# A change to a kernel

A Trainium2 kernel in Tile for eight cores. Each change is traced through the code before it is run; then its result is given, and at the end why.

## The inputs

From the reference program:

~~~python
kernel_name = 'mk_seq_preln_d2_jaxref_r8_d6b3ec'
~~~

The reference program's inputs, by name, type and shape, before any split over the cores:

~~~text
L0_attn_x: bfloat16 [2, 1024, 128]
L0_attn_Wq: bfloat16 [16, 64, 128]
L0_attn_bq: bfloat16 [16, 64]
L0_attn_Wk: bfloat16 [16, 64, 128]
L0_attn_bk: bfloat16 [16, 64]
L0_attn_Wv: bfloat16 [16, 64, 128]
L0_attn_bv: bfloat16 [16, 64]
L0_attn_proj: bfloat16 [1024, 128]
L0_ffn_W: bfloat16 [128, 128]
L0_ffn_Wp: bfloat16 [32, 128]
L0_ffn_bp: bfloat16 [32]
L0_ffn_sim: bfloat16 [32, 4]
L0_ffn_temp: bfloat16 [1]
L0_ffn_Wd0: bfloat16 [1, 128]
L0_ffn_Wu0: bfloat16 [128, 1]
L0_ffn_Wd1: bfloat16 [2, 128]
L0_ffn_Wu1: bfloat16 [128, 2]
L0_ffn_Wd2: bfloat16 [4, 128]
L0_ffn_Wu2: bfloat16 [128, 4]
L0_ffn_Wd3: bfloat16 [8, 128]
L0_ffn_Wu3: bfloat16 [128, 8]
L1_attn_W_k: bfloat16 [128, 128]
L1_attn_W_v: bfloat16 [128, 128]
L1_attn_W_o: bfloat16 [128, 128]
L1_ffn_Wr1: bfloat16 [128, 32]
L1_ffn_br1: bfloat16 [32]
L1_ffn_Wr2: bfloat16 [32, 8]
L1_ffn_br2: bfloat16 [8]
L1_ffn_Ws1: bfloat16 [128, 512]
L1_ffn_bs1: bfloat16 [512]
L1_ffn_Ws2: bfloat16 [512, 128]
L1_ffn_bs2: bfloat16 [128]
L1_ffn_We1: bfloat16 [8, 128, 512]
L1_ffn_be1: bfloat16 [8, 512]
L1_ffn_We2: bfloat16 [8, 512, 128]
L1_ffn_be2: bfloat16 [8, 128]
~~~

## The kernel

This version passes the check below. Parts that the changes do not touch are left out, as marked.

~~~python
import numpy as np
from contextlib import ExitStack
import concourse.bass as bass
from concourse import mybir
from concourse.masks import make_identity
F32 = mybir.dt.float32
BF16 = mybir.dt.bfloat16
F16 = mybir.dt.float16
ACTF = mybir.ActivationFunctionType
ALU = mybir.AluOpType
AX = mybir.AxisListType
EPS = 1e-5
GROUPS = [list(range(8))]
def input_shard_spec():
    heads = ("core_b", "hbm")
    return {
        "L0_attn_x": ("core_a", None, None),
        "L0_attn_Wq": (heads, None, None),
        "L0_attn_Wk": (heads, None, None),
        "L0_attn_Wv": (heads, None, None),
        "L0_attn_bq": (heads, None),
        "L0_attn_bv": (heads, None),
    }
class _Once:
    def __init__(self, pool):
        self.pool, self.tiles = pool, {}
    def tile(self, shape, dt, name):
        if name not in self.tiles:
            self.tiles[name] = self.pool.tile(shape, dt, name=name)
        return self.tiles[name]
def kernel(tc, ins, outs):
    with ExitStack() as ctx:
        _kernel(ctx, tc, ins, outs)
def _kernel(ctx, tc, ins, outs):
    nc = tc.nc
    out = outs[0]
    sb = _Once(ctx.enter_context(tc.tile_pool(name="sb", bufs=1)))
    psS = ctx.enter_context(tc.tile_pool(name="psS", bufs=2, space=bass.MemoryType.PSUM))
    psZ = ctx.enter_context(tc.tile_pool(name="psZ", bufs=1, space=bass.MemoryType.PSUM))
    psM = ctx.enter_context(tc.tile_pool(name="psM", bufs=2, space=bass.MemoryType.PSUM))
    pP = ctx.enter_context(tc.tile_pool(name="pP", bufs=6))
    nc.scalar.preload_act_table_set("natural_log_exp_and_others")
    def after(inst, earlier):
        tc.add_manual_dep(inst.ins, earlier.ins.name,
                          mybir.DependencyInfo(mybir.DependencyClass.NoSync, mybir.DependencyReason.DATA), reason="order")
    def sps(shape, dt=F32):
        return psS.tile(shape, dt, name="s_ps", tag="s")
    def mps(shape, dt=F32):
        return psM.tile(shape, dt, name="m_ps", tag="m")
    x = ins["L0_attn_x"]
    xb = sb.tile([128, 8, 128], BF16, name="xb")
# ... lines 52 to 54 left out
    pj = sb.tile([128, 16, 128], BF16, name="pj")
    wqkv = sb.tile([128, 3, 2, 128], BF16, name="wqkv")
    for i, nme in enumerate(("Wq", "Wk", "Wv")):
        nc.sync.dma_start(out=wqkv[:, i], in_=ins["L0_attn_" + nme][:, :, :].rearrange("(a two) d e -> (two d) a e", two=2))
    bqT = sb.tile([128, 2], BF16, name="bqT")
    with nc.allow_non_contiguous_dma(reason="small"):
        nc.sync.dma_start(out=bqT[:], in_=ins["L0_attn_bq"][:, :].rearrange("(a two) d -> (two d) a", two=2))
    bvT = sb.tile([128, 2], BF16, name="bvT")
# ... lines 63 to 65 left out
    wb1 = sb.tile([128, 128], BF16, name="wb1")
    nc.sync.dma_start(out=wb1[:], in_=ins["L0_ffn_W"][:, :])
    wb2 = sb.tile([64, 128], BF16, name="wb2")
    wu = sb.tile([128, 32], BF16, name="wu")
# ... lines 70 to 72 left out
    ident = sb.tile([128, 128], BF16, name="ident")
    make_identity(nc, ident[:])
    nmask = sb.tile([128, 128], BF16, name="nmask")
# ... lines 76 to 78 left out
    identh = sb.tile([128, 128], F16, name="identh")
    nc.gpsimd.tensor_copy(out=identh[:], in_=ident[:])
    sim = sb.tile([32, 4], BF16, name="sim")
    bp = sb.tile([32, 1], BF16, name="bp")
    temp = sb.tile([32, 1], BF16, name="temp")
    bpb = sb.tile([128, 32], BF16, name="bpb")
# ... lines 85 to 91 left out
        with nc.allow_non_contiguous_dma(reason="small"):
            nc.sync.dma_start(out=wu[:, 8 * g:8 * g + r], in_=ins[f"L0_ffn_Wu{g}"][:, :])
    for r in range(2):
        nc.sync.dma_start(out=pj[64 * r:64 * r + 64], in_=ins["L0_attn_proj"][:, :].rearrange("(j d) e -> d j e", d=64))
    xo = sb.tile([128, 2, 128], BF16, name="xo")
    xov = x[0, bass.ds((pid_sp % 4) * 256, 256), :].rearrange("(h u) d -> h u d", h=4)
    for j in range(2):
        for a in range(2):
            nc.sync.dma_start(out=xo[64 * j + 32 * a:64 * j + 32 * a + 32, :, :],
                              in_=xov[2 * a + j].rearrange("(k u) d -> u k d", k=2))
    wc = sb.tile([128, 3, 128], BF16, name="wc")
    for i, nme in enumerate(("L1_attn_W_k", "L1_attn_W_v", "L1_attn_W_o")):
        nc.sync.dma_start(out=wc[:, i, :], in_=ins[nme][:, :])
    wkc = sb.tile([16, 128], BF16, name="wkc")
    nc.sync.dma_start(out=wkc[:], in_=ins["L1_attn_W_k"][bass.ds(pid_sp * 16, 16), :])
    w1 = sb.tile([128, 9, 512], BF16, name="w1")
    w1b = sb.tile([128, 9, 512], BF16, name="w1b")
    w2 = sb.tile([128, 9, 4, 128], BF16, name="w2")
    nc.sync.dma_start(out=w1[:, 0:8, :], in_=ins["L1_ffn_We1"][:, :, :].rearrange("e c i -> c e i"))
    nc.sync.dma_start(out=w1[:, 8, :], in_=ins["L1_ffn_Ws1"][:, :])
    nc.sync.dma_start(out=w1b[:, 0:8, :], in_=ins["L1_ffn_We1"][:, 127, :].partition_broadcast(128))
    nc.sync.dma_start(out=w1b[:, 8, :], in_=ins["L1_ffn_Ws1"][127, :].partition_broadcast(128))
    wr1 = sb.tile([128, 32], BF16, name="wr1")
    wr1b = sb.tile([128, 32], BF16, name="wr1b")
    nc.sync.dma_start(out=wr1[:], in_=ins["L1_ffn_Wr1"][:, :])
    nc.sync.dma_start(out=wr1b[:], in_=ins["L1_ffn_Wr1"][127, :].partition_broadcast(128))
    wr2 = sb.tile([33, 8], BF16, name="wr2")
    nc.sync.dma_start(out=wr2[0:32, :], in_=ins["L1_ffn_Wr2"][:, :])
    nc.sync.dma_start(out=wr2[32:33, :], in_=ins["L1_ffn_br2"][:].unsqueeze(0))
    b2 = sb.tile([9, 128], BF16, name="b2")
    nc.sync.dma_start(out=b2[0:8, :], in_=ins["L1_ffn_be2"][:, :])
    nc.sync.dma_start(out=b2[8:9, :], in_=ins["L1_ffn_bs2"][:].unsqueeze(0))
    nc.sync.dma_start(out=w2[:, 0:8, :, :], in_=ins["L1_ffn_We2"][:, :, :].rearrange("e (p k) c -> p e k c", k=4))
    nc.sync.dma_start(out=w2[:, 8, :, :], in_=ins["L1_ffn_Ws2"][:, :].rearrange("(p k) c -> p k c", k=4))
    mhalf = sb.tile([128, 1], F32, name="mhalf")
    nc.vector.memset(mhalf[:], -0.5)
    epsc = sb.tile([128, 1], F32, name="epsc")
    nc.vector.memset(epsc[:], EPS)
    V = sb.tile([128, 8, 4, 65], F16, name="V")
    nc.gpsimd.memset(V[:, :, :, 64:65], 1.0)
    bdm = sb.tile([128, 128], BF16, name="bdm")
    nc.gpsimd.memset(bdm[:], 1.0)
    bdv = bdm[:].rearrange("p (b k) -> p b k", k=8)
    nc.gpsimd.affine_select(out=bdv, in_=bdv, pattern=[[-8, 16], [0, 8]], compare_op=ALU.is_ge,
                            fill=0.0, base=0, channel_multiplier=1)
    nc.gpsimd.affine_select(out=bdv, in_=bdv, pattern=[[8, 16], [0, 8]], compare_op=ALU.is_ge,
                            fill=0.0, base=7, channel_multiplier=-1)
    ones32 = sb.tile([32, 32], F32, name="ones32")
    nc.gpsimd.memset(ones32[:], 1.0)
    KA = sb.tile([128, 32, 32], BF16, name="KA")
    QA = sb.tile([128, 32, 32], BF16, name="QA")
    KT = sb.tile([128, 1024], BF16, name="KT")
    QTz = [sb.tile([128, 1024], BF16, name=f"QTz{g}") for g in range(4)]
    nc.gpsimd.memset(KA[:], 0.0)
    nc.gpsimd.memset(KA[:, :, 10:12], 1.0)
    nc.gpsimd.memset(QA[:], 0.0)
    nc.gpsimd.memset(QA[:, :, 8:10], 1.0)
    for g in range(4):
        nc.gpsimd.memset(QTz[g][:], 0.0)
    perm = sb.tile([128, 2, 256], F32, name="perm")
    nc.gpsimd.memset(perm[:], 0.0)
    permv = perm[:].rearrange("p k (a j u) -> p k j a u", a=2, j=2)
    for j in range(2):
        for k in range(2):
            nc.gpsimd.tensor_copy(out=permv[:, k, j, :, 32 * k:32 * k + 32],
                                  in_=ident[:, 64 * j:64 * j + 64].rearrange("p (a u) -> p a u", a=2))
    def rstd_act(rs, var):
        nc.scalar.activation(rs, var, ACTF.Ln, bias=epsc[:])
        return nc.scalar.activation(rs, rs, ACTF.Exp, scale=-0.5)
    rs_exp = [None, None]
    xn = sb.tile([128, 8, 128], F16, name="xn")
    xnT = sb.tile([128, 1024], F16, name="xnT")
    A16 = sb.tile([128, 2, 2, 128], F16, name="A16")
    cb = sb.tile([128, 2, 2], F32, name="cb")
    wvT = sb.tile([128, 256], BF16, name="wvT")
    qT = [sb.tile([128, 1024], F16, name=f"qT{h}") for h in range(4)]
    x1 = [sb.tile([128, 128], F32, name=f"x1_{k}") for k in range(2)]
    zn = [sb.tile([128, 8, 2, 64], F16, name=f"zn{a}") for a in range(2)]
    bvf = sb.tile([128, 2], F32, name="bvf")
    nc.gpsimd.tensor_copy(out=bvf[:], in_=bvT[:])
    zs2 = [sb.tile([128, n], F16, name=f"zs{m}") for m, n in enumerate((1024, 1024))]
    dens = sb.tile([128, 4, 8], F32, name="dens")
    warm = sb.tile([128, 512], BF16, name="warm")
    nc.vector.memset(warm[:], 0.0)
    w_ps = psZ.tile([128, 512], F32, name="w_ps", tag="z1")
    for _ in range(9):
        nc.tensor.matmul(w_ps[:], lhsT=warm[:, 0:128], rhs=warm[:], start=True, stop=True)
    xT0 = [None]
    def a_ln(q):
        st = sb.tile([128, 4, 6], F32, name=f"stA{q}")
        mv = sb.tile([128, 4, 2], F32, name=f"mvA{q}")
        rs = sb.tile([128, 4], F32, name=f"rsA{q}")
        nm = sb.tile([128, 4], F32, name=f"nmA{q}")
        for k in range(4):
            nc.vector.bn_stats(out=st[:, k, :], in_=xb[:, 4 * q + k, :])
        for k in range(4):
            nc.vector.bn_aggr(out=mv[:, k, :], in_=st[:, k, :])
        rs_exp[q] = rstd_act(rs[:], mv[:, :, 1])
        nm_op = nc.vector.scalar_tensor_tensor(out=nm[:], in0=mv[:, :, 0], scalar=-1.0, in1=rs[:], op0=ALU.mult, op1=ALU.mult)
        if q == 1:
            after(nm_op, xT0[0])
        for k in range(4):
            if k != 3:
                norm[q] = nc.vector.tensor_scalar(out=xn[:, 4 * q + k, :], in0=xb[:, 4 * q + k, :], scalar1=rs[:, k:k + 1],
                                        scalar2=nm[:, k:k + 1], op0=ALU.mult, op1=ALU.add)
            else:
                nc.scalar.activation(xn[:, 4 * q + k, :], xb[:, 4 * q + k, :], ACTF.Identity, scale=rs[:, k:k + 1],
                                     bias=nm[:, k:k + 1])
    norm = [None, None]
    def a_transpose(q):
        t_ps = mps([128, 512], F16)
        for k in range(4):
            nc.tensor.transpose(t_ps[:, 128 * k:128 * (k + 1)], xn[:, 4 * q + k, :], identh[:])
        if q == 0:
            xT0[0] = nc.vector.tensor_copy(out=xnT[:, 0:512], in_=t_ps[:])
        else:
            nc.vector.tensor_copy(out=xnT[:, 512:1024], in_=t_ps[:])
    def a_weights():
        a_ps = [sps([128, 256]) for _ in range(2)]
        for j in range(2):
            r = slice(64 * j, 64 * j + 64)
            for a in range(2):
                nc.tensor.matmul(a_ps[j][:, 128 * a:128 * a + 128], lhsT=wqkv[r, 0, a, :], rhs=wqkv[r, 1, a, :],
                                 start=True, stop=True)
            after(nc.scalar.copy(out=A16[:, j].rearrange("p a f -> p (a f)"), in_=a_ps[j][:]), rs_exp[0])
        c_ps = [mps([128, 2]) for _ in range(2)]
        for j in range(2):
            r = slice(64 * j, 64 * j + 64)
            for a in range(2):
                nc.tensor.matmul(c_ps[j][:, a:a + 1], lhsT=wqkv[r, 1, a, :], rhs=bqT[r, a:a + 1], start=True, stop=True)
            nc.scalar.copy(out=cb[:, j], in_=c_ps[j][:])
    def a_wv():
        wv_ps = mps([128, 256], BF16)
        for a in range(2):
            nc.tensor.transpose(wv_ps[:, 128 * a:128 * a + 128], wqkv[:, 2, a, :], ident[:])
        nc.vector.tensor_copy(out=wvT[:], in_=wv_ps[:])
    def make_q(h, o, act):
        q_ps = psZ.tile([128, 512], F32, name="q_ps", tag="z1") if h == 1 and o == 0 else mps([128, 512])
        sl = slice(512 * o, 512 * o + 512)
        nc.tensor.matmul(q_ps[:], lhsT=A16[:, h % 2, h // 2, :], rhs=xnT[:, sl], start=True, stop=True)
        c = cb[:, h % 2, h // 2:h // 2 + 1]
        if act:
            nc.scalar.activation(qT[h][:, sl], q_ps[:], ACTF.Identity, bias=c)
        else:
            nc.vector.tensor_scalar(out=qT[h][:, sl], in0=q_ps[:], scalar1=c, scalar2=None, op0=ALU.add)
    def make_v(k2):
        v_ps = mps([128, 2, 256])
        for o in range(2):
            nc.tensor.matmul(v_ps[:, o, :], lhsT=xnT[:, 256 * k2 + 128 * o:256 * k2 + 128 * o + 128], rhs=wvT[:],
                             start=True, stop=True)
        dst = V[:, 2 * k2:2 * k2 + 2, :, 0:64]
        src = v_ps[:].rearrange("p o (h d) -> p o h d", h=4)
        if k2 % 2 == 0:
            nc.scalar.copy(out=dst, in_=src)
        else:
            nc.vector.tensor_copy(out=dst, in_=src)
    NB = [(0, 4), (4, 4)]
    CH = [(0, slice(0, 128)), (1, slice(0, 128))]
    PIECES = [[[(0, 0, 4, 0), (1, 1, 4, 512), (3, 3, 4, 896)], [(2, 2, 4, 0)]],
# ... lines 251 to 253 left out
    identf = sb.tile([128, 128], F32, name="identf")
    mxs = sb.tile([128, 32], F32, name="mxs")
    nmx = sb.tile([32, 128], F32, name="nmx")
    def row_max():
        nc.vector.tensor_copy(out=identf[:], in_=ident[:])
        for h in range(4):
            for blk in range(8):
                s_ps = sps([128, 1024])
                n = 128 * blk + 128
                for o in range(0, n, 512):
                    w = min(512, n - o)
                    nc.tensor.matmul(s_ps[:, o:o + w], lhsT=qT[h][:, 128 * blk:128 * blk + 128], rhs=xnT[:, o:o + w],
                                     start=True, stop=(o + w < n), skip_group_check=True)
                nc.tensor.matmul(s_ps[:, n - 128:n], lhsT=nmask[:], rhs=ident[:], start=False, stop=True, skip_group_check=True)
                nc.vector.tensor_reduce(out=mxs[:, 8 * h + blk:8 * h + blk + 1], in_=s_ps[:, 0:n], axis=AX.X, op=ALU.max)
        t_ps = mps([32, 128])
        nc.tensor.matmul(t_ps[:], lhsT=mxs[:], rhs=identf[:], start=True, stop=True)
        nc.vector.tensor_scalar(out=nmx[:], in0=t_ps[:], scalar1=-1.0, scalar2=None, op0=ALU.mult)
    def scores(h, pieces):
        s_ps = sps([128, 1024])
        for i, lo, hi, o in pieces:
            nc.tensor.matmul(s_ps[:, o:o + 128 * (hi - lo)], lhsT=xnT[:, 128 * i:128 * i + 128],
                             rhs=qT[h][:, 128 * lo:128 * hi], start=True, stop=(i != lo), skip_group_check=True)
            if i == lo:
                nc.tensor.matmul(s_ps[:, o:o + 128], lhsT=ident[:], rhs=nmask[:], start=False, stop=True, skip_group_check=True)
            if safe[0]:
                for blk in range(lo, hi):
                    row = 8 * h + blk
                    nc.tensor.matmul(s_ps[:, o + 128 * (blk - lo):o + 128 * (blk - lo) + 128],
                                     lhsT=identf[0:32, row:row + 1].to_broadcast([32, 128]), rhs=nmx[:],
                                     start=False, stop=True, skip_group_check=True)
        used = max(o + 128 * (hi - lo) for _, lo, hi, o in pieces)
        p_sb = pP.tile([128, 1024], BF16, name="p_sb", tag="p")
        nc.scalar.activation(p_sb[:, 0:used], s_ps[:, 0:used], ACTF.Exp, scale=0.125)
        return p_sb
    def pv(m, h, part, p_sb, z):
        first = part == 0
        b0 = NB[m][0]
        for i, lo, hi, o in PIECES[m][part]:
            for sblk in range(hi - 1, lo - 1, -1):
                nc.tensor.matmul(z[:, sblk - b0, :], lhsT=p_sb[:, o + 128 * (sblk - lo):o + 128 * (sblk - lo) + 128],
                                 rhs=V[:, i, h, :], start=first, stop=False, skip_group_check=True)
                first = False
    def znorm(m, h, z):
        b0, nb = NB[m]
        d = dens[:, h, b0:b0 + nb]
        nc.vector.tensor_copy(out=d, in_=z[:, 0:nb, 64])
        rd = pP.tile([128, 4], F32, name="rd", tag="rd")
        nc.vector.reciprocal(out=rd[:, 0:nb], in_=d)
        nc.vector.tensor_tensor(out=zn[h // 2][:, b0:b0 + nb, h % 2, :], in0=z[:, 0:nb, 0:64],
                                in1=rd[:, 0:nb].unsqueeze(2).to_broadcast([128, nb, 64]), op=ALU.mult)
    zt_mm = [None, None]
    q_mm, qa_done, qt_mm = [None, None], [None, None], [None, None]
    def ztrans(m, a):
        b0, nb = NB[m]
        t_ps = mps([128, 512], F16)
        for k in range(nb):
            zt_mm[m] = nc.tensor.transpose(t_ps[:, 128 * k:128 * k + 128], zn[a][:, b0 + k].rearrange("p j d -> p (j d)"), identh[:])
        w = 128 * nb
        nc.vector.tensor_scalar(out=zs2[m][:, w * a:w * a + w], in0=t_ps[:, 0:w], scalar1=bvf[:, a:a + 1], scalar2=None, op0=ALU.add)
    def bps(m, shape, dt=F32):
        return mps(shape, dt) if m == 0 else psZ.tile(shape, dt, name="b_ps", tag="z1")
    projected = [False] * 2
    def proj(m):
        k, r = CH[m]
        o_ps = bps(m, [128, 128])
        for j16 in range(16):
            for j in range(2):
                q = slice(64 * j, 64 * j + 64)
                mm = nc.tensor.matmul(o_ps[q, :], lhsT=zs2[m][q, j16::16], rhs=pj[q, j16, :],
                                      start=(j16 == 0), stop=(j16 == 15), tile_position=(64 * j, 64 * j))
                if m == 1 and j16 + j == 0:
                    after(mm, q_mm[0])
            if j16 % 4 == 3 and j16 < 15:
                yield
        st = nc.vector.scalar_tensor_tensor(out=x1[k][:], in0=o_ps[:], scalar=0.125, in1=xo[:, k, :],
# ... lines 330 to 333 left out
    RB = 196
    rhsB = sb.tile([128, RB], F16, name="rhsB")
    biasB = sb.tile([128, 36], F32, name="biasB")
    wuT = sb.tile([32, 128], BF16, name="wuT")
    wcT = sb.tile([128, 3, 128], BF16, name="wcT")
    G = sb.tile([128, 128], BF16, name="G")
    wkcT = sb.tile([128, 16], BF16, name="wkcT")
    def prep_weights():
        simf = sb.tile([32, 4], F32, name="simf")
        sq = sb.tile([32, 4], F32, name="simsq")
# ... lines 344 to 347 left out
        nrm = sb.tile([32, 4], F32, name="nrm")
        nc.vector.tensor_scalar(out=nrm[:], in0=n_ps[:], scalar1=1e-24, scalar2=None, op0=ALU.max)
        nc.scalar.activation(nrm[:], nrm[:], ACTF.Ln)
        nc.scalar.activation(nrm[:], nrm[:], ACTF.Exp, scale=-0.5)
        sc = sb.tile([32, 1], F32, name="sc")
        nc.gpsimd.tensor_scalar(out=sc[:], in0=temp[:], scalar1=float(np.log(1.0 / 0.01)), scalar2=None, op0=ALU.min)
        nc.scalar.activation(sc[:], sc[:], ACTF.Exp)
        bp128 = sb.tile([32, 128], BF16, name="bp128")
        nc.gpsimd.tensor_copy(out=bp128[:], in_=bp[:].to_broadcast([32, 128]))
        simn = sb.tile([32, 4], F16, name="simn")
# ... lines 358 to 370 left out
        yield
        s_ps = mps([128, 8])
        nc.tensor.matmul(s_ps[:, 0:4], lhsT=wb2[0:32, :], rhs=simn[:], start=True, stop=True)
        nc.tensor.matmul(s_ps[:, 4:8], lhsT=bp128[:], rhs=simn[:], start=True, stop=True)
        nc.vector.tensor_copy(out=rhsB[:, 160:164], in_=s_ps[:, 0:4])
        nc.vector.tensor_copy(out=biasB[:, 32:36], in_=s_ps[:, 4:8])
        nc.gpsimd.tensor_copy(out=biasB[:, 0:32], in_=bpb[:])
        yield
    def prep_c():
# ... lines 380 to 388 left out
        mg = sb.tile([128, 128], BF16, name="mg")
# ... lines 390 to 395 left out
    def prep_ffn():
        subs = [nc.gpsimd.tensor_tensor(out=wr1[:], in0=wr1[:], in1=wr1b[:], op=ALU.subtract)]
        nc.sync.dma_start(out=wr1[127:128, :], in_=ins["L1_ffn_br1"][:].unsqueeze(0))
        for e in range(9):
            subs.append(nc.gpsimd.tensor_tensor(out=w1[:, e, :], in0=w1[:, e, :], in1=w1b[:, e, :], op=ALU.subtract))
        for sub in subs:
            tc.add_manual_dep(sub.ins, qa_copy[0].ins.name,
                              mybir.DependencyInfo(mybir.DependencyClass.NoSync, mybir.DependencyReason.DATA), reason="late")
        nc.sync.dma_start(out=w1[127:128, 0:8, :], in_=ins["L1_ffn_be1"][:, :].unsqueeze(0))
        nc.sync.dma_start(out=w1[127:128, 8, :], in_=ins["L1_ffn_bs1"][:].unsqueeze(0))
    x2 = sb.tile([128, 2, 128], F32, name="x2")
    x2nT = [sb.tile([128, 128], BF16, name=f"x2nT{m}") for m in range(2)]
    every = [sb.tile([128, 8, 128], BF16, name=f"every{m}") for m in range(2)]
    def lnorm(src, dst, r, tag):
        st = sb.tile([128, 6], F32, name=f"st_{tag}")
        mv = sb.tile([128, 2], F32, name=f"mv_{tag}")
        rs = sb.tile([128, 1], F32, name=f"rs_{tag}")
        nc.vector.bn_stats(out=st[r], in_=src)
        nc.vector.bn_aggr(out=mv[r], in_=st[r])
        nc.vector.tensor_scalar(out=rs[r], in0=mv[r, 1:2], scalar1=EPS, scalar2=None, op0=ALU.add)
        nc.gpsimd.tensor_tensor(out=rs[r], in0=rs[r], in1=mhalf[r], op=ALU.pow)
        nc.vector.tensor_scalar(out=dst, in0=src, scalar1=mv[r, 0:1], scalar2=rs[r], op0=ALU.subtract, op1=ALU.mult)
    t2_mm = [None, None]
    def stage_b(m):
# ... lines 420 to 422 left out
        x1n = sb.tile([128, 128], F16, name=f"x1n{m}")
        lnorm(xk[r], x1n[r], r, f"b{m}")
        yield
        yield
        t_ps = bps(m, [128, 128], F16)
        mm = nc.tensor.transpose(t_ps[:, 0:n], x1n[r], identh[r, r])
        if m == 1:
            after(mm, qt_mm[0])
        x1nT = sb.tile([128, 128], F16, name=f"x1nT{m}")
        nc.vector.tensor_copy(out=x1nT[:, 0:n], in_=t_ps[:, 0:n])
        yield
        b_ps = bps(m, [128, RB])
        nc.tensor.matmul(b_ps[r], lhsT=x1nT[:, 0:n], rhs=rhsB[:], start=True, stop=True)
        pr = sb.tile([128, 36], F32, name=f"pr{m}")
        nc.vector.tensor_tensor(out=pr[r], in0=b_ps[r, 128:164], in1=biasB[r], op=ALU.add)
        psq = sb.tile([128, 32], F32, name=f"psq{m}")
        pn = sb.tile([128, 1], F32, name=f"pn{m}")
        nc.gpsimd.tensor_tensor(out=psq[r], in0=pr[r, 0:32], in1=pr[r, 0:32], op=ALU.mult)
        nc.vector.tensor_reduce(out=pn[r], in_=psq[r], axis=AX.X, op=ALU.add)
        mx = sb.tile([128, 1], F32, name=f"mxb{m}")
        nc.vector.tensor_reduce(out=mx[r], in_=pr[r, 32:36], axis=AX.X, op=ALU.max)
        lg = sb.tile([128, 4], F32, name=f"lg{m}")
        nc.vector.tensor_scalar(out=lg[r], in0=pr[r, 32:36], scalar1=mx[r], scalar2=None, op0=ALU.subtract)
        gate = sb.tile([128, 4], F32, name=f"gate{m}")
        nc.vector.tensor_scalar(out=gate[r], in0=pr[r, 32:36], scalar1=mx[r], scalar2=None, op0=ALU.is_ge)
        hd = sb.tile([128, 32], BF16, name=f"hd{m}")
# ... lines 449 to 453 left out
        ex = sb.tile([128, 4], F32, name=f"ex{m}")
        se = sb.tile([128, 1], F32, name=f"se{m}")
        nc.scalar.activation(ex[r], lg[r], ACTF.Exp, scale=pn[r], accum_out=se[r])
        nc.vector.tensor_tensor(out=xk[r], in0=xk[r], in1=b_ps[r, 0:128], op=ALU.add)
        yield
        h_ps = bps(m, [32, 128], BF16)
        hdT = sb.tile([32, 128], BF16, name=f"hdT{m}")
        nc.tensor.transpose(h_ps[:, 0:n], hd[r], ident[r, r])
        nc.vector.tensor_copy(out=hdT[:, 0:n], in_=h_ps[:, 0:n])
        yield
        l_ps = bps(m, [128, 128])
        nc.tensor.matmul(l_ps[r], lhsT=hdT[:, 0:n], rhs=wuT[:], start=True, stop=True)
        nc.vector.reciprocal(out=se[r], in_=se[r])
        nc.vector.scalar_tensor_tensor(out=x2[r, k, :], in0=l_ps[r], scalar=se[r], in1=xk[r], op0=ALU.mult, op1=ALU.add)
        x2n = sb.tile([128, 128], BF16, name=f"x2n{m}")
        lnorm(x2[r, k, :], x2n[r], r, f"c{m}")
        yield
        yield
        t2_ps = bps(m, [128, 128], BF16)
        t2_mm[m] = nc.tensor.transpose(t2_ps[:, 0:n], x2n[r], ident[r, r])
        nc.vector.tensor_copy(out=x2nT[m][:], in_=t2_ps[:, 0:n])
        with tc.collective(replica_groups=GROUPS, shared_outs=[every[m][:]], sems=1) as cc:
            (recv,) = cc.sems
            inc = cc.remote_dma_broadcast_einops(every[m][:], x2nT[m][:], remote_sem=recv, repeat="R p f -> S p R f")
            cc.wait_inc(recv, inc, acquire=[every[m][:]])
        yield
    qa_copy = [None]
    def c_prep(m):
        b0, nb = NB[m]
        q_ps = bps(m, [128, 4, 2, 16])
        for c in range(nb):
            for b in range(2):
                mm = q_mm[m] = nc.tensor.matmul(q_ps[:, c, b, :], lhsT=every[m][:, 4 * b + c, :], rhs=wkcT[:], start=True, stop=True)
                if c + b == 0:
                    after(mm, zt_mm[1])
        KAf = KA[:, 4 * b0:4 * (b0 + nb)]
        QAf = QA[:, 4 * b0:4 * (b0 + nb)]
        nc.vector.tensor_copy(out=KAf[:, :, 0:8], in_=q_ps[:, 0:nb].rearrange("p c b (h k) -> p (c b h) k", h=2))
        qa_copy[0] = nc.gpsimd.tensor_copy(out=QAf[:, :, 0:8], in_=KAf[:, :, 0:8])
        sqt = sb.tile([128, 16, 8], F32, name=f"sqt{m}")[:, 0:4 * nb]
        nc.vector.tensor_tensor(out=sqt, in0=KAf[:, :, 0:8], in1=KAf[:, :, 0:8], op=ALU.mult)
        ssq = sb.tile([128, 16], F32, name=f"ssq{m}")[:, 0:4 * nb]
        nc.vector.tensor_reduce(out=ssq, in_=sqt, axis=AX.X, op=ALU.add)
        nc.vector.tensor_scalar(out=KAf[:, :, 8], in0=ssq, scalar1=-0.5, scalar2=None, op0=ALU.mult)
        nc.vector.scalar_tensor_tensor(out=KAf[:, :, 9], in0=ssq, scalar=-0.5, in1=KAf[:, :, 8],
                                       op0=ALU.mult, op1=ALU.subtract)
        qa_done[m] = nc.vector.tensor_copy(out=QAf[:, :, 10:12], in_=KAf[:, :, 8:10])
        yield
        yield
        kt_ps = mps([128, 512], BF16) if m == 0 else sps([128, 512], BF16)
        qt_ps = sps([128, 512], BF16) if m == 0 else bps(m, [128, 512], BF16)
        for c in range(nb):
            mm = nc.tensor.transpose(kt_ps[:, 128 * c:128 * c + 128], KAf[:, 4 * c:4 * c + 4].rearrange("p g k -> p (g k)"), ident[:])
            qt_mm[m] = nc.tensor.transpose(qt_ps[:, 128 * c:128 * c + 128], QAf[:, 4 * c:4 * c + 4].rearrange("p g k -> p (g k)"), ident[:])
        w = 128 * nb
        sl = slice(128 * b0, 128 * b0 + w)
        nc.vector.tensor_copy(out=KT[:, sl], in_=kt_ps[:, 0:w])
        for g in range(4):
            r = slice(32 * g, 32 * g + 32)
            if g % 2:
                nc.vector.tensor_copy(out=QTz[g][r, sl], in_=qt_ps[r, 0:w])
            else:
                nc.scalar.copy(out=QTz[g][r, sl], in_=qt_ps[r, 0:w])
        ready[m] = True
        yield
    csc = float(2.0 / np.sqrt(8.0))
    cx = [None, None]
    hold = [None]
    def c_exp(pieces):
        s_ps = sps([128, 1024])
        for g, i, lo, hi, o in pieces:
            nc.tensor.matmul(s_ps[:, o:o + 128 * (hi - lo)], lhsT=KT[:, 128 * i:128 * i + 128],
                             rhs=QTz[g][:, 128 * lo:128 * hi], start=True, stop=True)
        used = max(o + 128 * (hi - lo) for _, _, lo, hi, o in pieces)
        e = pP.tile([128, 1024], BF16, name="e_sb", tag="e", bufs=12)
        nc.scalar.activation(e[:, 0:used], s_ps[:, 0:used], ACTF.Exp, scale=csc)
        return e
    def pvmm(g, kblk, lo, hi, rhs, start=False):
        r = slice(32 * g, 32 * g + 32)
        t = cx[lo // 4]
        lo4 = lo % 4
        mm = nc.tensor.matmul(t[r, 128 * lo4:128 * (lo4 + hi - lo)], lhsT=KA[:, 4 * kblk + g, :], rhs=rhs,
                         start=start, stop=False, skip_group_check=True, tile_position=(0, 32 * g))
        if hold[0]:
            after(mm, hold[0])
    def transposes(e, cols, dst):
        t_ps = mps([128, 1024], BF16)
        for m, o in enumerate(cols):
            mm = nc.tensor.transpose(t_ps[:, 128 * m:128 * m + 128], e[:, o:o + 128], ident[:])
            if hold[0]:
                after(mm, hold[0])
        nc.vector.tensor_copy(out=dst, in_=t_ps[:, 0:128 * len(cols)])
    clock = [0]
    due = []
    sides = []
    def side_step():
        for gen in list(sides):
            try:
                next(gen)
            except StopIteration:
                sides.remove(gen)
    def tick():
        for item in [d for d in due if d[0] <= clock[0]]:
            due.remove(item)
            item[1]()
        side_step()
        clock[0] += 1
    def later(lag, fn):
        due.append((clock[0] + lag, fn))
        due.sort(key=lambda d: d[0])
    ready = [False] * 2
    def need(m):
        while not ready[m]:
            tick()
    def triangle4(b0):
        need(b0 // 4)
        es, ets = {}, {}
        late = []
        for g in range(4):
            es[g] = c_exp([(g, b0, b0, b0 + 4, 0), (g, b0 + 1, b0 + 1, b0 + 4, 512), (g, b0 + 3, b0 + 3, b0 + 4, 896)])
            ets[g] = pP.tile([128, 1024], BF16, name="et_sb", tag="et", bufs=8)
            def tr(g=g):
                transposes(es[g], [128, 256, 640, 384, 768], ets[g][:, 0:640])
            if b0 or g < 2:
                later(2, tr)
            else:
                late.append(tr)
            tick()
        e2 = c_exp([(g, b0 + 2, b0 + 2, b0 + 4, 256 * g) for g in range(4)])
        et2 = pP.tile([128, 1024], BF16, name="et_sb", tag="et", bufs=8)
        def tr2():
            transposes(e2, [128, 384, 640, 896], et2[:, 0:512])
        if b0:
            later(2, tr2)
        else:
            late.append(tr2)
        def up():
            for i, o in ((0, 0), (1, 512), (3, 896)):
                for g in range(4):
                    pvmm(g, b0 + i, b0 + i, b0 + 4, es[g][:, o:o + 128 * (4 - i)], start=(b0 == 0 and i == 0))
            for g in range(4):
                pvmm(g, b0 + 2, b0 + 2, b0 + 4, e2[:, 256 * g:256 * g + 256])
        def low():
            for j, hi, o in ((1, 1, 0), (2, 2, 128), (3, 2, 384)):
                for g in range(4):
                    pvmm(g, b0 + j, b0, b0 + hi, ets[g][:, o:o + 128 * hi])
            for g in range(4):
                pvmm(g, b0 + 3, b0 + 2, b0 + 3, et2[:, 128 * g:128 * g + 128])
        if b0 == 0:
            return late, up, low
        later(2, up)
        later(3, low)
        tick()
    def rect4(i0, first):
        need(1)
        es, ets = {}, {}
        for g in range(4):
            es[g] = c_exp([(g, i0 + i, 4, 8, 512 * i) for i in range(2)])
            ets[g] = pP.tile([128, 1024], BF16, name="et_sb", tag="et", bufs=8)
            later(2, lambda g=g: transposes(es[g], [512 * i + 128 * j for j in range(4) for i in range(2)], ets[g][:]))
            if g < 3:
                tick()
        def up():
            for i in range(2):
                for g in range(4):
                    pvmm(g, i0 + i, 4, 8, es[g][:, 512 * i:512 * i + 512], start=(first and i == 0))
        def low():
            for j in range(4):
                for g in range(4):
                    pvmm(g, 4 + j, i0, i0 + 2, ets[g][:, 256 * j:256 * j + 256])
        later(2, up)
        later(3, low)
        tick()
    def chunk_gen(m):
        yield
        yield from proj(m)
        yield from stage_b(m)
        sent[m] = True
    def ztrans_gen(m, h):
        ztrans(m, h // 2)
        if h == 3:
            chunks[m] = chunk_gen(m)
            sides.append(chunks[m])
        yield
    pend = []
    chunks = {}
    sent = [False] * 2
    def flush():
        m, h, part, p_sb, z = pend.pop(0)
        pv(m, h, part, p_sb, z)
        if part == len(PIECES[m]) - 1:
            znorm(m, h, z)
            if h % 2 == 1:
                sides.append(ztrans_gen(m, h))
    extra = {
        (0, 0, 0): [lambda: make_v(0)],
        (0, 0, 1): [lambda: make_v(1), lambda: make_q(2, 0, False)],
        (0, 1, 0): [lambda: a_ln(1), lambda: make_q(3, 0, False)],
        (0, 1, 1): [lambda: a_transpose(1)],
        (0, 2, 0): [lambda: sides.append(prep_weights())],
        (0, 2, 1): [lambda: make_q(0, 1, True), lambda: make_v(2)],
        (0, 3, 0): [lambda: make_q(1, 1, False)],
        (0, 3, 1): [lambda: make_v(3)],
        (1, 0, 3): [lambda: make_q(2, 1, False)],
        (1, 1, 2): [lambda: make_q(3, 1, False)],
        (1, 2, 0): [lambda: sides.append(prep_c())],
    }
    okt = sb.tile([128, 32], F32, name="okt")
    okm = sb.tile([128, 1], F32, name="okm")
    okc = sb.tile([128, 1], BF16, name="okc")
    ones1 = sb.tile([128, 1], BF16, name="ones1")
    nc.gpsimd.memset(ones1[:], 1.0)
    flag = sb.tile([1, 1], mybir.dt.int32, name="flag")
    def unsafe_check():
        if safe[0]:
            return
        dv = dens[:].rearrange("p h k -> p (h k)")
        nc.vector.tensor_scalar(out=okt[:], in0=dv, scalar1=1e-26, scalar2=None, op0=ALU.is_ge)
        nc.vector.scalar_tensor_tensor(out=okt[:], in0=dv, scalar=1e34, in1=okt[:], op0=ALU.is_le, op1=ALU.mult)
        nc.vector.tensor_reduce(out=okm[:], in_=okt[:], axis=AX.X, op=ALU.min)
    def make_flag():
        if safe[0]:
            return
        nc.vector.tensor_reduce(out=okc[:], in_=crecv_t[0][:, :, 32], axis=AX.X, op=ALU.min)
        f_ps = mps([1, 1])
        nc.tensor.matmul(f_ps[:], lhsT=okc[:], rhs=ones1[:], start=True, stop=True)
        nc.vector.tensor_scalar(out=flag[:], in0=f_ps[:], scalar1=127.5, scalar2=None, op0=ALU.is_lt)
    crecv_t = [None]
    def front():
        if safe[0]:
            row_max()
        else:
            a_ln(0)
            a_weights()
            a_wv()
            a_transpose(0)
            make_q(0, 0, True)
            make_q(1, 0, False)
        for m in range(2):
            for h in range(4):
                z = psZ.tile([128, NB[m][1], 65], F32, name=f"z_ps{h % 2}", tag=f"z{h % 2}")
                for part in range(len(PIECES[m])):
                    p_sb = scores(h, PIECES[m][part])
                    if len(pend) >= 2:
                        flush()
                    pend.append((m, h, part, p_sb, z))
                    if not safe[0]:
                        for fn in extra.get((m, h, part), []):
                            fn()
                    tick()
        flush()
        tick()
        flush()
        while sides[-1] is not chunks.get(1):
            side_step()
        prep0 = c_prep(0)
        next(prep0)
        while not projected[1]:
            next(chunks[1])
        for _ in prep0:
            pass
        while not sent[1]:
            side_step()
        cx[0] = psZ.tile([128, 512], F32, name="cx0", tag="z0")
        hold[0] = t2_mm[1]
        late, up, low = triangle4(0)
        with tc.high_priority(150):
            prep1 = c_prep(1)
            next(prep1)
        hold[0] = q_mm[1]
        for fn in late:
            fn()
        hold[0] = None
        with tc.high_priority(150):
            for _ in prep1:
                pass
        later(0, up)
        later(1, low)
        unsafe_check()
        cx[1] = psZ.tile([128, 512], F32, name="cx1", tag="z1")
        rect4(0, True)
        rect4(2, False)
        if not safe[0]:
            prep_ffn()
        triangle4(4)
        while due:
            tick()
    def back():
        csend = sb.tile([128, 8, 33], BF16, name="csend")
        crecv = sb.tile([128, 8, 33], BF16, name="crecv")
        csv = csend[:, :, 0:32].rearrange("p (b c) (f h k) -> p b c f h k", b=2, f=2, h=2)
        for f in range(2):
            ctxT = sb.tile([128, 512], BF16, name=f"ctxT{f}")
            if f == 0:
                nc.vector.tensor_copy(out=ctxT[:], in_=cx[f][:])
            else:
                nc.scalar.copy(out=ctxT[:], in_=cx[f][:])
            cn_ps = mps([128, 4, 128], BF16)
            for c in range(4):
                mm = nc.tensor.transpose(cn_ps[:, c, :], ctxT[:, 128 * c:128 * c + 128], ident[:])
            cnv = cn_ps[:].rearrange("p c (g k) -> p c g k", g=4)
            rden = sb.tile([128, 4, 4], F32, name=f"rden{f}")
# ... lines 756 to 759 left out
        d_ps = psZ.tile([128, 512], F32, name="d_ps", tag="z1")
        def keep_busy(n, earlier):
            for _ in range(n):
                d = nc.tensor.matmul(d_ps[:], lhsT=warm[:, 0:128], rhs=warm[:], start=True, stop=True)
                after(d, earlier)
            return d
# ... lines 766 to 771 left out
        x3 = sb.tile([128, 2, 128], F32, name="x3")
        x3nT = sb.tile([128, 256], BF16, name="x3nT")
        wgt = sb.tile([128, 2, 9], F32, name="wgt")
        y = sb.tile([128, 2, 128], F32, name="y")
        crc = sb.tile([128, 2, 8, 16], BF16, name="crc")
# ... lines 777 to 780 left out
        ctb = sb.tile([128, 256], BF16, name="ctb")
        nc.vector.tensor_copy(out=ctb[:], in_=ct_ps[:])
        ao_ps = mps([128, 2, 128])
        t_ps = mps([128, 256], BF16)
        x3n = sb.tile([128, 2, 128], BF16, name="x3n")
        for k in range(2):
# ... lines 787 to 789 left out
        y_ps = psZ.tile([128, 2, 128], F32, name="y_ps", tag="z0")
# ... lines 791 to 797 left out
        st = sb.tile([128, 2, 6], F32, name="st_d")
        mv = sb.tile([128, 2, 2], F32, name="mv_d")
        rs = sb.tile([128, 2], F32, name="rs_d")
# ... lines 801 to 810 left out
        for k in range(2):
            nc.tensor.transpose(t_ps[:, 128 * k:128 * (k + 1)], x3n[:, k, :], ident[:])
        tokv = x3nT[:].rearrange("p (a j u) -> p j a u", a=2, j=2)
        for k in range(2):
            nc.vector.tensor_copy(out=tokv[:, :, :, 32 * k:32 * k + 32],
                                  in_=t_ps[:, 128 * k:128 * k + 128].rearrange("p (j a u) -> p j a u", j=2, a=2))
        chain = [None]
        def mm_chained(first, *args, **kw):
            m = nc.tensor.matmul(*args, **kw)
            if first:
                if chain[0] is not None:
                    after(m, chain[0])
            else:
                chain[0] = m
        def ffn_in(e):
            h_ps = sps([128, 4, 256])
            w1v = w1[:, e, :].rearrange("p (i k) -> p k i", k=4)
            for k in range(4):
                mm_chained(k == 0, h_ps[:, k, :], lhsT=w1v[:, k, :], rhs=x3nT[:], start=True, stop=True)
            hs = pP.tile([128, 4, 256], BF16, name="hs", tag="hs", bufs=6)
            nc.scalar.activation(hs[:], h_ps[:], ACTF.Silu)
            return hs
        def ffn_out(e, hs):
            ye_ps = psZ.tile([128, 2, 128], F32, name="ye_ps", tag="z1") if e % 3 == 0 else mps([128, 2, 128])
# ... lines 835 to 838 left out
            for t in range(2):
                if e == 0:
                    nc.vector.tensor_scalar(out=y[:, t, :], in0=ye_ps[:, t, :], scalar1=wgt[:, t, e:e + 1], scalar2=None,
                                            op0=ALU.mult)
                else:
                    nc.vector.scalar_tensor_tensor(out=yb[:, t, :] if e == 7 else y[:, t, :], in0=ye_ps[:, t, :],
                                                   scalar=wgt[:, t, e:e + 1], in1=y[:, t, :], op0=ALU.mult, op1=ALU.add)
            if e == 4:
                nc.vector.tensor_tensor(out=y[:], in0=y[:], in1=y_ps[:], op=ALU.add)
        def ffn_shared(hs):
            for t in range(2):
                for k in range(4):
                    mm_chained(k + t == 0, y_ps[:, t, :], lhsT=hs[:, k, t::2], rhs=w2[:, 8, k, :], start=False, stop=False,
                               skip_group_check=True)
        def ffn_bias():
            wgb = sb.tile([128, 2, 9], BF16, name="wgb")
            nc.vector.tensor_copy(out=wgb[:], in_=wgt[:])
            wt_ps = mps([9, 2, 128], BF16)
            for k in range(2):
                nc.tensor.transpose(wt_ps[:, k, :], wgb[:, k, :], ident[:])
            wgT = sb.tile([9, 2, 128], BF16, name="wgT")
            nc.vector.tensor_copy(out=wgT[:], in_=wt_ps[:])
            for t in range(2):
                mm_chained(t == 0, y_ps[:, t, :], lhsT=wgT[:, t, :], rhs=b2[:], start=False, stop=False, skip_group_check=True)
        r_ps = mps([32, 256])
        nc.tensor.matmul(r_ps[:], lhsT=wr1[:], rhs=x3nT[:], start=True, stop=True)
        r1T = sb.tile([33, 256], BF16, name="r1T")
# ... lines 866 to 870 left out
        top = sb.tile([128, 2, 8], F32, name="top8")
        for k in range(2):
            nc.vector.max(out=top[:, k, :], in_=g_ps[:, k, :])
        ge = sb.tile([128, 2, 8], F32, name="ge")
        nc.vector.tensor_tensor(out=ge[:], in0=top[:], in1=top[:, :, 0:1].to_broadcast([128, 2, 8]), op=ALU.subtract)
        th = sb.tile([128, 2, 8], F32, name="thd")
        nc.scalar.activation(th[:], ge[:], ACTF.Tanh, scale=0.5)
        is1 = sb.tile([128, 2, 8], F32, name="is1")
        is2 = sb.tile([128, 2, 8], F32, name="is2")
# ... lines 880 to 884 left out
        sg = sb.tile([128, 2], F32, name="sgd")
        nc.vector.tensor_reduce(out=sg[:], in_=ge[:], axis=AX.X, op=ALU.add)
        nc.vector.reciprocal(out=sg[:], in_=sg[:])
        df = sb.tile([128, 2], F32, name="dfd")
        ww = sb.tile([128, 2, 2], F32, name="wwd")
        nc.vector.tensor_tensor(out=df[:], in0=ge[:, :, 0], in1=ge[:, :, 1], op=ALU.subtract)
        nc.vector.tensor_tensor(out=df[:], in0=df[:], in1=sg[:], op=ALU.mult)
        nc.scalar.activation(ww[:, :, 1], df[:], ACTF.Tanh, scale=0.25)
        nc.vector.tensor_scalar(out=ww[:, :, 0], in0=ww[:, :, 1], scalar1=-0.5, scalar2=0.5, op0=ALU.mult, op1=ALU.add)
        nc.gpsimd.memset(wgt[:, :, 8:9], 1.0)
# ... lines 895 to 897 left out
        yb = sb.tile([128, 2, 128], BF16, name="yb")
# ... lines 899 to 909 left out
        fin = sb.tile([128, 8, 2, 128], BF16, name="fin")
# ... lines 911 to 914 left out
        for b in range(2):
            ov = out[b, :, :].rearrange("(c p t) d -> p c (t d)", p=128, t=2)
            eng = nc.sync if b == 0 else nc.scalar
            eng.dma_start(out=ov, in_=fin[:, 4 * b:4 * b + 4].rearrange("p c f d -> p c (f d)"))
    front()
# ... lines 920 to 931 left out
~~~

## The check

Each version is built for the chip and then run in the instruction-level simulator with its race detector on. The run must end, and the outputs must be finite and agree with the reference within bounds. A version can fail by a data race, a semaphore race, a deadlock, NaN or inf, wrong values, a read of memory that it has not written, or a refusal by the build. The simulator fills memory that was never written with NaN and refuses most reads of bytes that still belong to an earlier tile. Tile gives a tile its slot at its first write; tiles of one tag take their slots in the order in which the code first writes them, while other ready work may be reordered; a deadlock over slots is found when the kernel is built.

## Change 1, to the kernel above

~~~diff
--- before.py
+++ after.py
@@ -141,13 +141,11 @@
     KA = sb.tile([128, 32, 32], BF16, name="KA")
     QA = sb.tile([128, 32, 32], BF16, name="QA")
     KT = sb.tile([128, 1024], BF16, name="KT")
-    QTz = [sb.tile([128, 1024], BF16, name=f"QTz{g}") for g in range(4)]
+    QT = sb.tile([128, 1024], BF16, name="QT")
     nc.gpsimd.memset(KA[:], 0.0)
     nc.gpsimd.memset(KA[:, :, 10:12], 1.0)
     nc.gpsimd.memset(QA[:], 0.0)
     nc.gpsimd.memset(QA[:, :, 8:10], 1.0)
-    for g in range(4):
-        nc.gpsimd.memset(QTz[g][:], 0.0)
     perm = sb.tile([128, 2, 256], F32, name="perm")
     nc.gpsimd.memset(perm[:], 0.0)
     permv = perm[:].rearrange("p k (a j u) -> p k j a u", a=2, j=2)
@@ -508,25 +506,25 @@
         w = 128 * nb
         sl = slice(128 * b0, 128 * b0 + w)
         nc.vector.tensor_copy(out=KT[:, sl], in_=kt_ps[:, 0:w])
-        for g in range(4):
-            r = slice(32 * g, 32 * g + 32)
-            if g % 2:
-                nc.vector.tensor_copy(out=QTz[g][r, sl], in_=qt_ps[r, 0:w])
-            else:
-                nc.scalar.copy(out=QTz[g][r, sl], in_=qt_ps[r, 0:w])
+        nc.scalar.copy(out=QT[:, sl], in_=qt_ps[:, 0:w])
         ready[m] = True
         yield
     csc = float(2.0 / np.sqrt(8.0))
     cx = [None, None]
     hold = [None]
-    def c_exp(pieces):
+    def c_exp(pieces, half=0):
         s_ps = sps([128, 1024])
         for g, i, lo, hi, o in pieces:
-            nc.tensor.matmul(s_ps[:, o:o + 128 * (hi - lo)], lhsT=KT[:, 128 * i:128 * i + 128],
-                             rhs=QTz[g][:, 128 * lo:128 * hi], start=True, stop=True)
+            r = slice(32 * g, 32 * g + 32)
+            nc.tensor.matmul(s_ps[:, o:o + 128 * (hi - lo)], lhsT=KT[r, 128 * i:128 * i + 128],
+                             rhs=QT[r, 128 * lo:128 * hi], start=True, stop=True, tile_position=(32 * g, 0))
         used = max(o + 128 * (hi - lo) for _, _, lo, hi, o in pieces)
         e = pP.tile([128, 1024], BF16, name="e_sb", tag="e", bufs=12)
-        nc.scalar.activation(e[:, 0:used], s_ps[:, 0:used], ACTF.Exp, scale=csc)
+        if half:
+            nc.scalar.activation(e[:].rearrange("p (a c) -> p a c", a=2)[:, :, 0:half],
+                                 s_ps[:].rearrange("p (a c) -> p a c", a=2)[:, :, 0:half], ACTF.Exp, scale=csc)
+        else:
+            nc.scalar.activation(e[:, 0:used], s_ps[:, 0:used], ACTF.Exp, scale=csc)
         return e
     def pvmm(g, kblk, lo, hi, rhs, start=False):
         r = slice(32 * g, 32 * g + 32)
@@ -542,7 +540,10 @@
             mm = nc.tensor.transpose(t_ps[:, 128 * m:128 * m + 128], e[:, o:o + 128], ident[:])
             if hold[0]:
                 after(mm, hold[0])
-        nc.vector.tensor_copy(out=dst, in_=t_ps[:, 0:128 * len(cols)])
+        src = t_ps[:, 0:128 * len(cols)]
+        if len(dst.shape) == 4:
+            src = src.rearrange("p (a j s) -> p a j s", a=dst.shape[1], j=dst.shape[2])
+        nc.vector.tensor_copy(out=dst, in_=src)
     clock = [0]
     due = []
     sides = []
@@ -579,10 +580,11 @@
             else:
                 late.append(tr)
             tick()
-        e2 = c_exp([(g, b0 + 2, b0 + 2, b0 + 4, 256 * g) for g in range(4)])
+        e2 = [c_exp([(2 * p + gg, b0 + 2, b0 + 2, b0 + 4, 512 * gg) for gg in range(2)], 256) for p in range(2)]
         et2 = pP.tile([128, 1024], BF16, name="et_sb", tag="et", bufs=8)
         def tr2():
-            transposes(e2, [128, 384, 640, 896], et2[:, 0:512])
+            for p in range(2):
+                transposes(e2[p], [128, 640], et2[:, 256 * p:256 * p + 256])
         if b0:
             later(2, tr2)
         else:
@@ -592,7 +594,7 @@
                 for g in range(4):
                     pvmm(g, b0 + i, b0 + i, b0 + 4, es[g][:, o:o + 128 * (4 - i)], start=(b0 == 0 and i == 0))
             for g in range(4):
-                pvmm(g, b0 + 2, b0 + 2, b0 + 4, e2[:, 256 * g:256 * g + 256])
+                pvmm(g, b0 + 2, b0 + 2, b0 + 4, e2[g // 2][:, 512 * (g % 2):512 * (g % 2) + 256])
         def low():
             for j, hi, o in ((1, 1, 0), (2, 2, 128), (3, 2, 384)):
                 for g in range(4):
@@ -606,21 +608,22 @@
         tick()
     def rect4(i0, first):
         need(1)
-        es, ets = {}, {}
-        for g in range(4):
-            es[g] = c_exp([(g, i0 + i, 4, 8, 512 * i) for i in range(2)])
-            ets[g] = pP.tile([128, 1024], BF16, name="et_sb", tag="et", bufs=8)
-            later(2, lambda g=g: transposes(es[g], [512 * i + 128 * j for j in range(4) for i in range(2)], ets[g][:]))
-            if g < 3:
-                tick()
+        es = {}
+        ets = [pP.tile([128, 2, 4, 2, 128], BF16, name="etr_sb", tag="etr", bufs=4) for _ in range(2)]
+        for i in range(2):
+            for p in range(2):
+                es[p, i] = c_exp([(2 * p + gg, i0 + i, 4, 8, 512 * gg) for gg in range(2)])
+                later(2, lambda i=i, p=p: transposes(es[p, i], [128 * j for j in range(8)], ets[p][:, :, :, i, :]))
+                if i + p < 2:
+                    tick()
         def up():
             for i in range(2):
                 for g in range(4):
-                    pvmm(g, i0 + i, 4, 8, es[g][:, 512 * i:512 * i + 512], start=(first and i == 0))
+                    pvmm(g, i0 + i, 4, 8, es[g // 2, i][:, 512 * (g % 2):512 * (g % 2) + 512], start=(first and i == 0))
         def low():
             for j in range(4):
                 for g in range(4):
-                    pvmm(g, 4 + j, i0, i0 + 2, ets[g][:, 256 * j:256 * j + 256])
+                    pvmm(g, 4 + j, i0, i0 + 2, ets[g // 2][:, g % 2, j].rearrange("p i s -> p (i s)"))
         later(2, up)
         later(3, low)
         tick()
~~~

### Trace

1. The diff, hunk by hunk.
 - `QTz[0..3]` (4 × 2048 bytes) and their memsets go; one `QT` [128,1024] bf16 comes.
 - `c_prep`: four quadrant copies become one ScalarE copy of `qt_ps` into `QT[:, sl]`.
 - `c_exp`: contraction over rows `32g..32g+31` with `tile_position=(32*g, 0)`; optional `half` exp on a two-part view.
 - `transposes`: a 4-D `dst` gets a matching view of the PSUM source.
 - `triangle4`: `e2` becomes two "e" tiles; `tr2` and `up` are re-indexed.
 - `rect4`: each score tile holds two heads for one key block; new tag "etr", bufs=4; `up` and `low` are re-indexed.

2. `QT` contents. `QAf[:, 4*c:4*c+4]` flattened as `(g k)` has 32 columns per g, so after transposing, head g of the local group lies in rows 32g to 32g+31. `KT` has the same layout. The old `QTz[g]` was zero outside those rows, so the 128-row product equalled the 32-row product. Within the 32 rows, columns 12 to 31 of `KA` and `QA` are zeroed by the initial memsets and columns 0 to 11 are filled. The sum is the same.

3. Who writes `QT` before each read? m=0 writes columns 0:512 and m=1 writes 512:1024, all 128 partitions. `triangle4(0)` reads queries 0 to 3, columns 0:512, after the `for _ in prep0` loop has traced that copy. `rect4` and `triangle4(4)` read 512:1024 after `prep1` is exhausted, with `need(1)` besides. The source `qt_ps[:, 0:w]` has w=512 and four transposes of 128 columns, so every byte is written. No printed line still uses `QTz`. The tail (lines 920 to 931) is left out.

4. Are row tiles legal here? For g=3 both operands start at partition 96 and the output at partition 0, so the position is (96, 0). The Trainium skill's TensorE page takes the row from the operand start and the column from the output start, at 0/32/64/96. `lhsT` is [32,128] and `rhs` at most [32,512], so one bank of output. The operands agree in partitions.

5. Can two row tiles write one PSUM bank together? The Trainium skill's PSUM page says this collides, and queue order alone does not help. `s_ps` is 1024 fp32, two banks: columns 0:512 and 512:1024.
 - Triangle es, g=2: outputs 0:512, 512:896, 896:1024, all from row tile 64. Bank 1 gets two matmuls from the same row tile.
 - e2, p=0: g=0 at 0:256 (bank 0), g=1 at 512:768 (bank 1). p=1: g=2 bank 0, g=3 bank 1. The old layout at `256 * g` would have mixed g=0 and g=1 in bank 0; the split into two tiles removes exactly that.
 - rect: gg=0 at 0:512, gg=1 at 512:1024, one row tile per bank.
 Between successive users of a slot stands the exp that reads the old tile, and the slot release depends on it. Row tile 0 of one tile and row tile 64 of the next tile in that slot are therefore separated by a ScalarE read. The suspicion closes on `512 * gg`.

6. Unwritten reads in the exp. With `half=256`, the view `(a c)`, a=2, c=512, sliced 0:256, reads columns 0:256 and 512:768, precisely those written. In rect, `used` = 1024 and both halves are full. In triangle es, 512+384+128 = 1024 columns are covered. `e` is written in the same ranges; readers of e2 take `[128, 640]` (128:256 and 640:768) and `512*(g%2)` to +256. All are inside.

7. e2 transposes. Block 128:256 is query b0+3 of the even head, 640:768 of the odd one. They land at `et2[:, 256*p]` and +128, so head g is at 128g: 0, 128, 256, 384. `low` reads `et2[:, 128*g:128*g+128]`. It matches. `dst` is 2-D, so the new branch is not taken.

8. rect transposes. `ets[p][:, :, :, i, :]` has shape [128,2,4,128], four dimensions. The source of 1024 columns becomes a=2, j=4, s=128. Source block 4a+j is head 2p+a, query 4+j. `t_ps` is 1024 bf16 = 2048 bytes, one bank. The destination has strides 1024, 256, 1: partition plus three free dims. VectorE reads one PSUM operand and writes SBUF.
 `low`: `ets[g//2][:, g%2, j]` is [128,2,128], with i stride 128 and s stride 1, so `(i s)` merges to 256 contiguous columns. The output is columns for i0 and i0+1 in `cx[0]`. The first trip j=0,g=0 takes block (0,0); the last j=3,g=3 takes ets[1], a=1, j=3. This equals the old order 256j+128i.

9. Timing of the deferred calls. Let rect4(0) start at clock C. Due times: es[0,0] C+2, es[1,0] C+3, es[0,1] C+4, es[1,1] C+5. Ticks occur for i+p of 0, 1, 1, so three, giving C+3; then `up` is due C+5 and `low` C+6. Both i slices of each `ets` are filled before `low`. The lambdas bind i and p as defaults, and `es` is local per call.

10. Slots. Tag "e", 12 slots: triangle4(0) takes 1 to 6, rect4(0) 7 to 10, rect4(2) 11 to 14, triangle4(4) 15 to 20. Tile 13 needs tile 1, whose last reader is triangle4(0)'s `up` at clock C, before rect4(2) begins at C+4. Tile 20 needs tile 8, read last by rect4(0)'s `up` at C+5, before triangle4(4) begins at C+8. Tag "et" has 5+5 tiles on 8 slots; its ninth needs the first, freed by `low` at C+1. Tag "etr" has four tiles on four slots. Is there a deadlock through the late work? `tr2` now takes two "m" tiles, each freed by its own copy; the hold on `q_mm[1]` is traced earlier and does not depend on those tiles, because `bps(1)` uses z1. No cycle.

11. Accumulation. `up` still starts `cx[1]` at i=0 once per g, in its own quadrant, and `low` adds to `cx[0]`, started by triangle4(0)'s `up` at C, before rect's `low` at C+6. Group order is kept.

12. Space. Freed: 3 × 2048 = 6144 bytes; added: etr 4 × 4096 = 16384; net +10240 per partition. The printed tiles come to roughly 177000 bytes before the change (the pP pool about 65700, w1/w1b/w2 27648), against about 208 KiB = 212992. Afterwards about 187000, well clear unless the hidden lines hold over 20 KB.

13. Weighing. No fault was found in indices, bytes, slots or order. The riskiest new access is the row-tiled score matmul pair running concurrently; it is closed by `512 * gg`, which gives each row tile its own bank. Some doubt remains over builder checks on the row position and over the hidden lines. The forecast is a pass.

Verdict before the run: it passes the check (chance of passing: 91 in 100).

### Result

The version passed the check.

## Why change 1 passed

A near version failed with a data race:

~~~text
concourse.bass_interp.WorkerRaceCondition: Worker process crashed during simulation: 1 (exit code 1), 2 (exit code 1), 3 (exit code 1), 4 (exit code 1), 5 (exit code 1), 6 (exit code 1), 7 (exit code 1), 8 (exit code 1)
[cut]
~~~

From that version to this one:

~~~diff
--- before.py
+++ after.py
@@ -513,5 +513,5 @@
     cx = [None, None]
     hold = [None]
-    def c_exp(pieces):
+    def c_exp(pieces, half=0):
         s_ps = sps([128, 1024])
         for g, i, lo, hi, o in pieces:
@@ -521,5 +521,9 @@
         used = max(o + 128 * (hi - lo) for _, _, lo, hi, o in pieces)
         e = pP.tile([128, 1024], BF16, name="e_sb", tag="e", bufs=12)
-        nc.scalar.activation(e[:, 0:used], s_ps[:, 0:used], ACTF.Exp, scale=csc)
+        if half:
+            nc.scalar.activation(e[:].rearrange("p (a c) -> p a c", a=2)[:, :, 0:half],
+                                 s_ps[:].rearrange("p (a c) -> p a c", a=2)[:, :, 0:half], ACTF.Exp, scale=csc)
+        else:
+            nc.scalar.activation(e[:, 0:used], s_ps[:, 0:used], ACTF.Exp, scale=csc)
         return e
     def pvmm(g, kblk, lo, hi, rhs, start=False):
@@ -577,8 +581,9 @@
                 late.append(tr)
             tick()
-        e2 = c_exp([(g, b0 + 2, b0 + 2, b0 + 4, 256 * g) for g in range(4)])
+        e2 = [c_exp([(2 * p + gg, b0 + 2, b0 + 2, b0 + 4, 512 * gg) for gg in range(2)], 256) for p in range(2)]
         et2 = pP.tile([128, 1024], BF16, name="et_sb", tag="et", bufs=8)
         def tr2():
-            transposes(e2, [128, 384, 640, 896], et2[:, 0:512])
+            for p in range(2):
+                transposes(e2[p], [128, 640], et2[:, 256 * p:256 * p + 256])
         if b0:
             later(2, tr2)
@@ -590,5 +595,5 @@
                     pvmm(g, b0 + i, b0 + i, b0 + 4, es[g][:, o:o + 128 * (4 - i)], start=(b0 == 0 and i == 0))
             for g in range(4):
-                pvmm(g, b0 + 2, b0 + 2, b0 + 4, e2[:, 256 * g:256 * g + 256])
+                pvmm(g, b0 + 2, b0 + 2, b0 + 4, e2[g // 2][:, 512 * (g % 2):512 * (g % 2) + 256])
         def low():
             for j, hi, o in ((1, 1, 0), (2, 2, 128), (3, 2, 384)):
~~~

The riskiest place is the row-tiled score matmuls. In the near version, `e2 = c_exp([(g, b0 + 2, b0 + 2, b0 + 4, 256 * g) for g in range(4)])` put four row tiles (0, 32, 64, 96) into one two-bank `s_ps`. Bank 0 (columns 0:512) took g=0 and g=1, and bank 1 took g=2 and g=3, on all output partitions.

Nothing waits between those TensorE writes. The Trainium skill's PSUM page says that different row tiles may not write one bank at the same time and that software must keep them apart. The message names no pair. The difference between the two versions takes these shared banks away, and the rest of it only follows from the new layout.

The passing version makes two tiles with offset `512 * gg`, so each row tile has its own bank. `half=256` keeps the exp on columns 0:256 and 512:768, the only ones written. In `rect4`, `512 * gg` does the same job, and in the es tiles every piece has the same g. When an `s_ps` slot is reused, the exp that read the old tile stands between the row tiles. The kernel before the change contracted all 128 rows through the zero-padded `QTz[g]`, so it had no row tiles here.

On a chip. No chip run of this version is shown, and a pass in the simulator leaves that open.

The trace in hindsight. Step 5 decided it: it names "g=0 and g=1 in bank 0" as the layout at `256 * g` and closes the risk with `512 * gg`; the same mix of g=2 and g=3 in bank 1 is unmentioned. Step 6 covers the gap that the new spacing leaves, and step 10's counts recount: 6+4+4+6 = 20 "e" tiles on 12 slots. The net growth in step 12, 16384 − 6144 = 10240 bytes, is right; its conclusion that the space suffices rests partly on left-out lines, as does step 3 on the tail. The pass settles the doubts over space and over the builder's view of `tile_position=(32 * g, 0)`.

To carry over. When full-array matmuls are turned into row-tiled ones, list for each PSUM bank which row tiles write it with no wait between them. If a bank gets two of one tiling mode on the same 32-partition quadrant, give the outputs separate banks or put a wait or an explicit drain between the writes; with separate banks, reads of the tile must then skip any columns left unwritten.
